# A change to a kernel

A Trainium2 kernel in raw Bass. Each change is traced through the code before it is run; then its result is given, and at the end why.

## The inputs

From the reference program:

~~~python
kernel_name = 'mk_audio_tower_d1_tok_audfeat768_r4_ad7947'
~~~

The reference program's inputs, by name, type and shape:

~~~text
x: float32 [32, 375, 192]
L0_tok_gamma: float32 [192]
L0_tok_beta: float32 [192]
L0_tok_w: float32 [192]
L0_tok_b: float32 [1]
L0_attn_w_qkv: float32 [192, 576]
L0_attn_b_qkv: float32 [576]
L0_attn_w_l: float32 [12, 12]
L0_attn_b_l: float32 [12]
L0_attn_w_w: float32 [12, 12]
L0_attn_b_w: float32 [12]
L0_attn_w_proj: float32 [192, 192]
L0_attn_b_proj: float32 [192]
L0_ffn_router_w: float32 [8, 192]
L0_ffn_Wg: float32 [8, 768, 192]
L0_ffn_Wu: float32 [8, 768, 192]
L0_ffn_Wd: float32 [8, 192, 768]
~~~

## The kernel

This version passes the check below. Parts that the changes do not touch are left out, as marked.

~~~python
import concourse.bass as bass
from concourse import mybir
from contextlib import ExitStack
F32 = mybir.dt.float32
F32R = mybir.dt.float32r
U32 = mybir.dt.uint32
I32 = mybir.dt.int32
ALU = mybir.AluOpType
ACT = mybir.ActivationFunctionType
AX = mybir.AxisListType
B, N, C = 32, 375, 192
KEEP = int(N * 0.7)
H, D = 12, 16
E, F = 8, 768
EPS = 1e-5
SCALE = D ** -0.5
TPP = 3
NP = N // TPP
XW = C + 2
X_RING = 3
AHEAD = 3
TILE = 88
SIZES = [TILE, TILE, KEEP - 2 * TILE]
CH = C // 2
QT = 10
ROWS = H * QT
RT = -(-KEEP // QT)
LAST = KEEP - QT * (RT - 1)
QP = RT * QT
P_RING = 6
Z_RING = 5
CA = 128
CB = C - CA
DUP = CA + 2 * CB
LAG_T = 4
SPLIT = (RT + 1) // 2
HALVES = ((0, SPLIT, 0, SPLIT * QT), (SPLIT, RT - SPLIT, SPLIT * QT, KEEP - SPLIT * QT))
# ... lines 38 to 46 left out
GW = GT * ROWS
BL_ROWS = (CB, CB + 32)
# ... lines 49 to 53 left out
def columns(table, name):
    names = list(table)
    at = sum(table[n] for n in names[:names.index(name)])
    return slice(at, at + table[name])
T = B * KEEP
REGION = -(-T // 128) * 128
TILES = (2 * T + E * 127) // 128
TILES += TILES % 2
SLOTS = -(-(E * REGION + (TILES + 2) * 128) // 128 ** 2) * 128 ** 2
PARTS = 3
PF = F // PARTS
BLANKS = SLOTS // 128 ** 2
PAIRS = TILES // 2 + 1
def build(nc, x, tok, early_w, late_w, WgT, WuT, WdT, out, xs, who, n_rows):
    outer = ExitStack()
    with outer:
# ... lines 70 to 78 left out
        ones = sb("ones", [128, 128])
        upper = sb("upper", [TILE, TILE])
        iota8 = sb("iota8", [TILE, 3, E])
        valid = sb("valid", [TILE, 3, E])
        run = sb("run", [TILE, E])
# ... lines 84 to 103 left out
        qh = alloc(att, "qh", [128, 4, RT * ROWS], F32R)
        kT = alloc(att, "kT", [128, 2 * 4 * KEEP], F32R)
# ... lines 106 to 111 left out
        prob = alloc(att, "prob", [128, P_RING, 3 * TILE])
        wz = alloc(att, "wz", [128, Z_RING, ROWS])
        hnT = alloc(att, "hnT", [128, 3, KEEP], F32R)
        hn = alloc(att, "hn", [TILE, 3, DUP])
        x_in = alloc(att, "x_in", [TILE, 3, XW])
# ... lines 117 to 147 left out
        idc = alloc(att, "idc", [TILE, 3], side="right")
# ... lines 149 to 153 left out
        hres = alloc(att, "hres", [TILE, 3, C], side="right")
        n2 = alloc(att, "n2", [TILE, 3, C], side="right")
# ... lines 156 to 161 left out
        lg = alloc(att, "lg", [TILE, 3, E], side="right")
# ... lines 163 to 173 left out
        slot_u = alloc(att, "slot_u", [TILE, 2, 3], U32, side="right")
        who_out = alloc(att, "who_out", [TILE, 2, 3, 2], U32, side="right")
# ... lines 176 to 193 left out
        dve_passed, pool_passed = sem("dve_passed"), sem("pool_passed")
        pool_c = sem("pool_c")
        consts_ready = sem("consts_ready")
        x_loaded = [sem(f"x_loaded{i}") for i in range(X_RING)]
        tok_loaded = sem("tok_loaded")
        dve_prep, dve_stat, dve_rank, pool_sel = sem("dve_prep"), sem("dve_stat"), sem("dve_rank"), sem("pool_sel")
# ... lines 200 to 203 left out
        prep_ready = sem("prep_ready")
        x_in_loaded = sem("x_in_loaded")
        x_res_loaded, x_res_ready = sem("x_res_loaded"), sem("x_res_ready")
        hn_ready, hnT_psum, hnT_ready = sem("hn_ready"), sem("hnT_psum"), sem("hnT_ready")
# ... lines 208 to 223 left out
        slots_ready, ids_sent = sem("slots_ready"), sem("ids_sent")
        blank_ready = sem("blank_ready")
        ids_zeroed = sem("ids_zeroed")
# ... lines 227 to 245 left out
        class Chain:
            def __init__(self, eng, signal, per):
                self.eng, self.sem, self.per, self.n, self.base = eng, signal, per, 0, 0
            def start(self, n):
                self.base, self.n = n * self.per, 0
            def mark(self, ins):
                self.n += 1
                ins.then_inc(self.sem, 1)
            def sync(self, apart=None):
                if apart is not None:
                    wait_apart(self.eng, self.sem, self.base + self.n, apart)
                else:
                    self.eng.wait_ge(self.sem, self.base + self.n)
            def link(self, ins):
                self.mark(ins)
                self.sync()
            def end(self):
                assert self.n == self.per, (self.n, self.per)
        def wait_apart(eng, signal, value, passed):
            eng.wait_ge(signal, value)
            eng.sem_inc(passed, 1)
        def wait(eng, signal, value):
            if not isinstance(value, int) or value > 0:
                eng.wait_ge(signal, value)
# ... lines 270 to 273 left out
        def batches_ahead(eng, body, between=None):
            for b in range(B):
                body(b, b % 2, b > 0, True, b < B - 1, b < B - 2)
            if between is not None:
                between()
            body(B, B % 2, True, False, False, False)
        def w_blocks(j):
            pairs = []
            for i in range(2):
                pairs.append((lambda w, c=i * DUP: w[:, c:c + CA], w_raw[:, j, i * C:i * C + CA]))
                pairs.append((lambda w, c=i * DUP + CA: w[:, c:c + 2 * CB].rearrange("p (a q) -> p a q", a=2),
                              w_raw[:, j, i * C + CA:i * C + C].unsqueeze(1).to_broadcast([128, 2, CB])))
            pairs.append((lambda w: w[:, 2 * DUP:2 * DUP + C], w_raw[:, j, 2 * C:3 * C]))
            return pairs
# ... lines 288 to 294 stand in the diff
        def lagging(b, r, lag, prev, this):
            if r >= lag:
                return [(b, r - lag)] if this else []
            return [(b - 1, r - lag + RT)] if prev else []
        SCORES, TURNED, VALUES = (0, 1, 5), (2, 3), 4
        def score_bank(r):
# ... lines 301 to 307 left out
        def halves(b, r, step, nxt, this, prev):
            own = [(b, g, j) for (g, j), at in HALF_SLOTS.items() if at[step] == r + RT and this and prev]
            own += [(b, g, j) for g, at in FIRST_HALVES.items() for j in range(2) if at[step] == r and this and not prev]
            return own + [(b + 1, g, j) for (g, j), at in HALF_SLOTS.items() if at[step] == r and nxt]
        def value_steps(b, r, prev, this):
            steps = [(bb, p, r - AV[p]) for bb, p, have in ((b, 0, this), (b - 1, 1, prev)) if have]
            return [(bb, p, s) for bb, p, s in steps if 0 <= s < QUADS]
        def values_over(b, r, prev, this):
            return [(bb, p) for bb, p, have in ((b, 0, this), (b - 1, 1, prev)) if have and r == VALUES_OUT[p]]
        @block.sync
        def _(sp):
            sp.sem_inc(h_stored, 32)
            sp.sem_inc(n_stored, 64)
            xv = x.rearrange("b (p t) c -> p b t c", t=TPP)
            def load_rows(s):
# ... lines 323 to 328 stand in the diff
            sp.dma_start(late[:], late_w).then_inc(w_loaded, 16)
            def load_x(b):
                sp.dma_start(x_in[:, 0:2, :], xs[bass.ds(b * N, 2 * TILE), :].rearrange("(t p) w -> p t w", p=TILE)).then_inc(x_in_loaded, 16)
                sp.dma_start(x_in[0:SIZES[2], 2, :], xs[bass.ds(b * N + 2 * TILE, SIZES[2]), :]).then_inc(x_in_loaded, 16)
            def load_res(b):
                sp.dma_start(x_res[:, 0:2, :], xs[bass.ds(b * N, 2 * TILE), 0:C].rearrange("(t p) w -> p t w", p=TILE)).then_inc(x_res_loaded, 16)
                sp.dma_start(x_res[0:SIZES[2], 2, :], xs[bass.ds(b * N + 2 * TILE, SIZES[2]), 0:C]).then_inc(x_res_loaded, 16)
            def store(b):
                sp.wait_ge(hres_ready, b + 1)
                sp.dma_start(out[bass.ds(b * KEEP, 2 * TILE), :].rearrange("(t p) w -> p t w", p=TILE), hres[:, 0:2, :]).then_inc(h_stored, 16)
                sp.dma_start(out[tok_rows(b, 2), :], hres[0:SIZES[2], 2, :]).then_inc(h_stored, 16)
                sp.wait_ge(n2_ready, b + 1)
                for c, src in ((slice(0, C), slice(0, C)), (slice(C, DUP), slice(CA, C))):
                    sp.dma_start(n_rows[bass.ds(b * KEEP, 2 * TILE), c].rearrange("(t p) w -> p t w", p=TILE), n2[:, 0:2, src]).then_inc(n_stored, 16)
                    sp.dma_start(n_rows[tok_rows(b, 2), c], n2[0:SIZES[2], 2, src]).then_inc(n_stored, 16)
            def chosen(s):
                sp.wait_ge(scattered[s % X_RING], 16 * TPP * (s // X_RING + 1))
# ... lines 346 to 349 left out
            sp.wait_ge(hn_ready, 1)
            load_x(1)
            load_rows(X_RING + 1)
            sp.wait_ge(blank_ready, 1)
            for k in range(BLANKS):
                sp.dma_start(who.rearrange("(k p n) o -> k p n o", p=128, n=128)[k], nobody[:]).then_inc(ids_zeroed, 16)
            sp.dma_start(n_rows[T:T + 128, :], blank[:]).then_inc(ids_zeroed, 16)
            sp.dma_start(out[T:T + 128, :], blank[:, 0:C]).then_inc(ids_zeroed, 16)
            def body(b, odd, prev, this, nxt, nxt2):
                if nxt2:
                    chosen(b + 2)
                    sp.wait_ge(hn_ready, b + 2)
# ... lines 362 to 368 left out
            def load_weights(experts):
                for e in experts:
                    for k in range(2):
                        src = (WgT, WuT)[k][:, e * 2 * F:(e + 1) * 2 * F].rearrange("p (j f) -> p j f", j=2)
                        sp.dma_start(raw3[k][:, 1:3, e, :], src).then_inc(raw_loaded[k][e], 16)
            def heads_over():
                sp.wait_ge(u_psum, 2 * QUADS * B)
                sp.wait_ge(ids_zeroed, 16 * (BLANKS + 2))
# ... lines 377 to 379 left out
            sp.dma_start(wd[:], WdT).then_inc(wd_loaded, 16)
            sp.wait_ge(att_over, 4)
            sp.wait_ge(n_stored, 64 * B + 64)
            sp.wait_ge(h_stored, 32 * B + 32)
            sp.wait_ge(tab_ready, 1)
            sp.wait_ge(ids_sent, 16 * 6 * B)
            def load_who(i, s, n):
                at = sp.value_load(tile_at[0:1, bass.ds(i, 1)], min_val=0, max_val=SLOTS - 128)
                if not isinstance(n, int):
                    sp.wait_ge(who_loaded[s], 16 * n)
                sp.dma_start(who_all[:, bass.ds(2 * i, 2)], who[bass.ds(at, 128), :]).then_inc(who_loaded[s], 16)
# ... lines 391 to 395 left out
            sp.wait_ge(added, 16 * TILES)
        @block.gpsimd
        def _(pool):
            ch = Chain(pool, pool_c, 0)
            ch.link(pool.memset(ident[:], 0.0))
            ch.link(pool.affine_select(out=ident[:], in_=ident[:], compare_op=ALU.not_equal, fill=1.0, base=0,
                                       pattern=[[-1, 128]], channel_multiplier=1))
            ch.link(pool.memset(half[:], -0.5))
            ch.link(pool.memset(earlier[:], 1.0))
            for t in range(TPP):
                ch.link(pool.affine_select(out=earlier[:, t, :].rearrange("p (a q) -> p a q", a=TPP),
                                           in_=earlier[:, t, :].rearrange("p (a q) -> p a q", a=TPP),
                                           compare_op=ALU.is_gt, fill=0.0, base=t,
                                           pattern=[[-1, TPP], [-TPP, NP]], channel_multiplier=TPP))
            ch.link(pool.iota(row0[:], pattern=[[N, B]], base=0, channel_multiplier=0,
                              allow_small_or_imprecise_dtypes=True))
            pool.sem_inc(consts_ready, 1)
            sel_c = Chain(pool, pool_sel, 8)
            def sel_score(s):
                c = sel_c
                c.start(s)
                rstd = xr[:, s % X_RING, :, C + 1]
                wait_apart(pool, dots_ready, s + 1, pool_passed)
                c.link(pool.tensor_scalar(sve[:], rstd, EPS, None, ALU.add))
                c.link(pool.tensor_tensor(sra[:], sve[:], half[0:NP, :], ALU.pow))
                c.link(pool.tensor_tensor(srb[:], sra[:], sra[:], ALU.mult))
                c.mark(pool.tensor_tensor(srb[:], srb[:], sve[:], ALU.mult))
                c.sync(pool_passed)
                c.link(pool.tensor_scalar(srb[:], srb[:], -0.5, 0.5, ALU.mult, ALU.add))
                c.link(pool.tensor_tensor(srb[:], srb[:], sra[:], ALU.mult))
                c.link(pool.tensor_tensor(rstd, srb[:], sra[:], ALU.add))
                c.mark(pool.tensor_tensor(score[:, s % X_RING], dots[:, s % X_RING], rstd, ALU.mult))
                c.sync(pool_passed)
                pool.tensor_scalar(score[:, s % X_RING], score[:, s % X_RING], c0[:, 0:1], None, ALU.add).then_inc(score_ready, 1)
                pool.wait_ge(score_ready, s + 1)
                c.end()
            def scatter(s):
                wait_apart(pool, place_ready, s + 1, pool_passed)
# ... lines 434 to 463 stand in the diff
                ch.link(pool.memset(blank[:], 0.0))
                pool.sem_inc(blank_ready, 1)
                ch.link(pool.iota(base8[:], pattern=[[REGION, E]], base=0, channel_multiplier=0,
                                  allow_small_or_imprecise_dtypes=True))
                ch.link(pool.iota(tix[:], pattern=[[1, 3]], base=-1, channel_multiplier=2,
                                  allow_small_or_imprecise_dtypes=True))
                for n in range(3):
                    ch.link(pool.memset(octal[:, n:n + 1], float(8 ** n)))
                ch.link(pool.memset(sign[0:CB, :], 1.0))
                ch.link(pool.memset(sign[CB:CA, :], -1.0))
                ch.link(pool.memset(kept[0:CB, :], 0.0))
                ch.link(pool.memset(kept[CB:CA, :], 1.0))
                ch.link(pool.memset(upto8[:], 1.0))
# ... lines 477 to 492 stand in the diff
                n = tiles_of(g)
                for j in range(2):
                    pool.tensor_tensor(q_full[:, g % 2, j, 0:n * ROWS].rearrange("p (r h q) -> p r h q", r=n, h=H),
                                       qs[:, j, GT * QT * g:GT * QT * g + QT * n].rearrange("p (r q) -> p r q", r=n).unsqueeze(2).to_broadcast([128, n, H, QT]),
                                       wl[:, j, :].unsqueeze(1).unsqueeze(3).to_broadcast([128, n, H, QT]),
                                       ALU.mult).then_inc(q_full_ready, 1)
                pool.wait_ge(q_full_ready, 2 * k + 2)
            def k_again(b, odd):
                wait_apart(pool, kT_hi, b + 1, pool_passed)
                par = odd * 4 * KEEP
                pool.tensor_copy(kT[0:CB, par + 3 * KEEP:par + 4 * KEEP], kT[0:CB, par + 2 * KEEP:par + 3 * KEEP]).then_inc(kT_again, 1)
# ... lines 504 to 511 left out
            def normalize(b):
                c = norm_c
                c.start(b)
                wait_apart(pool, ve_ready, b + 1, pool_passed)
                c.link(pool.tensor_scalar(ve[:], mv2[:, :, 1], EPS, None, ALU.add))
                c.link(pool.tensor_tensor(ra[:], ve[:], half[0:TILE, :], ALU.pow))
                c.link(pool.tensor_tensor(rb[:], ra[:], ra[:], ALU.mult))
                c.mark(pool.tensor_tensor(rb[:], rb[:], ve[:], ALU.mult))
                c.sync(pool_passed)
                c.link(pool.tensor_scalar(rb[:], rb[:], -0.5, 0.5, ALU.mult, ALU.add))
                c.link(pool.tensor_tensor(rb[:], rb[:], ra[:], ALU.mult))
                c.link(pool.tensor_tensor(rb[:], rb[:], ra[:], ALU.add))
                wait(pool, n2T_psum, b)
                wait_apart(pool, n_stored, 64 * b + 64, pool_passed)
                for t in range(3):
                    ins = pool.tensor_scalar(n2[:, t, :], hres[:, t, :], mv2[:, t, 0:1], rb[:, t:t + 1], ALU.subtract, ALU.mult)
# ... lines 528 to 577 stand in the diff
            def gather(i, s, n):
                pool.wait_ge(who_loaded[s], 16 * n + 16)
                wait(pool, xgT_psum, i - 1)
                pool.tensor_copy(from_row[:, s:s + 1], who_all[:, bass.ds(2 * i, 1)]).then_inc(index_ready, 1)
            def gather_go(i, s, n):
                pool.indirect_dma_start(out=xg[:, s, :], out_offset=None, in_=n_rows,
                                        in_offset=bass.IndirectOffsetOnAxis(ap=from_row[:, s:s + 1], axis=0)).then_inc(xg_loaded[s], 16)
            def add(i, s):
                wait(pool, added, 16 * i)
                pool.tensor_copy(to_row[:, s:s + 1], who_all[:, bass.ds(2 * i, 1)]).then_inc(index_ready, 1)
            def add_go(i, s):
                pool.indirect_dma_start(out=out, out_offset=bass.IndirectOffsetOnAxis(ap=to_row[:, s:s + 1], axis=0),
                                        in_=yo[:, s, :], in_offset=None, compute_op=ALU.add).then_inc(added, 16)
            def step(i, s, n):
                gather(i, s, n)
                wait_apart(pool, index_ready, 2 * i - 2, pool_passed)
# ... lines 594 to 596 left out
                wait_apart(pool, y_ready, i - 2, pool_passed)
                add_go(i - 3, 1 - s)
            for i in range(3):
                gather(i, i % 2, i // 2)
                wait_apart(pool, index_ready, i + 1, pool_passed)
# ... lines 602 to 606 left out
            for i in range(TILES - 3, TILES):
                add(i, i % 2)
                pool.wait_ge(index_ready, TILES + i + 1)
                wait_apart(pool, y_ready, i + 1, pool_passed)
                add_go(i, i % 2)
        @block.scalar
        def _(act):
            def wide(s):
                act.wait_ge(score_ready, s + 1)
                wait(act, rows_ready, s)
                nc.scalar.activation(sc_wide[:], score[:, s % X_RING].unsqueeze(2).to_broadcast([NP, TPP, NP]), ACT.Copy).then_inc(wide_ready, 1)
            def hnT_out(b):
                act.wait_ge(hnT_psum, b + 1)
                for j in range(2):
                    ins = nc.scalar.activation(hnT[:, 2 * j, :], bank[6 + j][:, 0:KEEP], ACT.Copy)
                ins.then_inc(hnT_hi, 1)
            def q_out(b):
                act.wait_ge(q_psum, b + 1)
                wait(act, q_full_ready, 2 * NG * b)
                for j in range(2):
                    ins = nc.scalar.activation(qs[:, j, 0:KEEP], bank[6 + j][:, 0:KEEP], ACT.Identity, bias=bqk[:, j:j + 1], scale=SCALE)
                ins.then_inc(qs_ready, 1)
            def k_out(b, odd):
                act.wait_ge(k_psum, b + 1)
                for j in range(2):
                    ins = nc.scalar.activation(kT[:, odd * 4 * KEEP + 2 * j * KEEP:odd * 4 * KEEP + (2 * j + 1) * KEEP], bank[6 + j][:, 0:KEEP],
                                               ACT.Identity, bias=bqk[:, 2 + j:3 + j])
                ins.then_inc(kT_hi, 1)
# ... lines 635 to 639 left out
            def q_hi(b, g, j):
# ... lines 641 to 643 left out
                wait(act, s_psum, (b - 1) * RT + GT * g + tiles_of(g))
                nc.scalar.activation(qh[:, 2 * j, g * GW:g * GW + n], q_full[:, g % 2, j, 0:n], ACT.Copy).then_inc(qh_hi, 1)
            def exp_out(b, r):
                act.wait_ge(max_done, b * RT + r + 1)
                wait(act, t_psum, b * RT + r - P_RING + 1)
                nc.scalar.activation(prob[0:ROWS, (b * RT + r) % P_RING, 0:KEEP], score_bank(r)[0:ROWS, 0:KEEP], ACT.Exp,
                                     bias=nmax[0:ROWS, r:r + 1], accum_out=zsum[0:ROWS, r:r + 1]).then_inc(exp_done, 1)
            def mix_scaled(b, r):
                act.wait_ge(rz_ready, b * RT + r + 1)
                wait(act, t_psum, b * RT + r - Z_RING + 1)
                nc.scalar.activation(wz[:, (b * RT + r) % Z_RING, :], mix, ACT.Copy, scale=rz[:, r:r + 1]).then_inc(wz_ready, 1)
            def p_out(b, r):
                n, half = queries_of(r), half_of(r)
                act.wait_ge(t_psum, b * RT + r + 1)
                if r == HALVES[half][0]:
                    wait(act, u_psum, QUADS * (2 * (b - 1) + half + 1))
# ... lines 660 to 665 left out
            def body(b, odd, prev, this, nxt, between={}):
                for r in range(RT):
# ... lines 668 to 685 left out
                    for bb, q in lagging(b, r, 1, prev, this):
                        mix_scaled(bb, q)
                    for bb, g, j in halves(b, r, 0, nxt, this, prev):
                        q_hi(bb, g, j)
            wide(0)
            act.wait_ge(w_loaded, 32)
            act.wait_ge(bq_ready, 1)
            for j in range(2):
                for dst, src in w_blocks(j):
                    ins = nc.scalar.activation(dst(wq[:, 2 * j]), src, ACT.Copy)
            ins.then_inc(w_hi_ready, 1)
# ... lines 697 to 709 stand in the diff
                for e in experts:
                    for k in range(2):
                        act.wait_ge(raw_loaded[k][e], 16)
                        nc.scalar.activation(w3[k][:, 0, e, :], raw3[k][:, 1, e, :], ACT.Copy).then_inc(first_hi, 1)
                        wait(act, rest_split, 2 * e + k - 1)
                        nc.scalar.activation(hh[:, k, :].bitcast(F32R), raw3[k][:, 2, e, :], ACT.Copy, scale=sign[:, 0:1]).then_inc(rest_hi, 1)
            batches(act, body, {N2T: lambda: round_weights((0, 1)), ROUTE + 3: lambda: round_weights((2,))})
            act.wait_ge(ed_ready, B)
            act.sem_inc(att_over, 1)
# ... lines 719 to 721 left out
            def x_hi_out(i, s):
                act.wait_ge(xgT_psum, i + 1)
                wait(act, gu_psum, PARTS * (i - 1))
                nc.scalar.activation(x_hi[:, s], bank[6][:, 0:256].rearrange("p (j q) -> p j q", j=2), ACT.Copy).then_inc(x_hi_ready, 1)
            def gate(i, k):
                act.wait_ge(gu_psum, PARTS * i + k + 1)
                wait(act, hh_ready, PARTS * (i - 1) + k + 1)
                nc.scalar.activation(sg[:, k * PF:(k + 1) * PF], bank[k][:, 0:PF], ACT.Silu).then_inc(silu_done, 1)
            def hT_out(i):
                act.wait_ge(hT_psum, i + 1)
                wait(act, y_psum, i)
# ... lines 733 to 753 left out
        def _(pe):
            pe.wait_ge(consts_ready, 1)
# ... lines 756 to 760 left out
            def hnT_in(b):
                pe.wait_ge(hn_ready, b + 1)
                wait(pe, pos_used, b - 1)
# ... lines 764 to 767 left out
                ins.then_inc(hnT_psum, 1)
            HN_PRODUCTS = ((0, 0), (0, 1), (1, 0), (2, 2), (3, 2))
            def qk_in(b, which, signal):
                for c in range(2):
                    at = which * DUP + c * CA
# ... lines 773 to 784 left out
            def scores(b, r, odd):
# ... lines 786 to 789 left out
                wait(pe, exp_done, b * RT + r - 2)
# ... lines 791 to 795 left out
            def mix_turn(b, r):
                n = queries_of(r)
                pe.wait_ge(wz_ready, b * RT + r + 1)
                wait(pe, p_ready, b * RT + r - 1)
# ... lines 800 to 804 left out
            def av(b, p, s, odd):
                first, count, at, n = HALVES[p]
                pe.wait_ge(v_ready, b + 1)
                pe.wait_ge(p_ready, b * RT + first + count)
                if s == 0:
                    wait(pe, oT_ready, 2 * b + p)
# ... lines 811 to 838 left out
            def pos_in(b):
                pe.wait_ge(oh_ready, b + 1)
                pe.matmul(bank[7][0:TILE, 0:3 * E], upper[:], ohs[:].rearrange("p t e -> p (t e)"), start=True, stop=True)
                pe.matmul(bank[7][0:TILE, 3 * E:6 * E], ones[0:TILE, 0:TILE], ohs[:].rearrange("p t e -> p (t e)"), start=True, stop=True).then_inc(pos_psum, 1)
            def body(b, odd, prev, this, nxt, between={}):
                for r in range(RT):
# ... lines 845 to 850 left out
                    if b + AHEAD < B and r == TURN:
                        wait(pe, oT_ready, 2 * b)
                        turn_scores(b + AHEAD, VALUES)
                    if b + AHEAD < B and r == AV[0]:
                        pe.wait_ge(place_ready, b + AHEAD + 1)
# ... lines 856 to 865 left out
                    if prev and r == PROJ:
# ... lines 867 to 869 left out
                    if nxt and r == VV:
                        if prev:
                            pe.wait_ge(hres_ready, b)
                        else:
                            pe.wait_ge(kT_ready, b + 2)
                        v_in(b + 1)
                    if prev and r == N2T:
                        if nxt:
                            pe.wait_ge(v_ready, b + 2)
                        n2T_in(b - 1)
# ... lines 880 to 885 stand in the diff
            pe.wait_ge(prep_ready, 2)
            pe.wait_ge(w_loaded, 32)
            hnT_in(0)
            pe.wait_ge(w_lo_ready, 1)
            pe.wait_ge(hnT_ready, 1)
            qk_in(0, 0, q_psum)
# ... lines 892 to 897 left out
            pe.wait_ge(place_ready, AHEAD)
            batches(pe, body)
            pe.wait_ge(pos_psum, B)
            pe.sem_inc(att_over, 1)
# ... lines 902 to 910 left out
            def x_turn(i, s, n):
                pe.wait_ge(xg_loaded[s], 16 * n + 16)
                wait(pe, x_lo_ready, i)
# ... lines 914 to 916 left out
            def gate_up(i, s, k, at):
                pe.wait_ge(x_lo_ready, i + 1)
                wait(pe, hh_ready, PARTS * (i - 1) + k + 1)
# ... lines 920 to 925 left out
            def h_turn(i, s):
                pe.wait_ge(hh_ready, PARTS * i + PARTS)
                wait(pe, hT_ready, i)
# ... lines 929 to 931 left out
            def down(i, at):
                pe.wait_ge(hT_ready, i + 1)
                wait(pe, y_ready, i)
# ... lines 935 to 941 left out
            def pair(n, first, last):
                at = experts(n)
                for s in range(2):
# ... lines 945 to 948 left out
                    gate_up(i, s, 1, at[s])
                    if not (last and s == 1):
                        x_turn(i + 1, 1 - s, n + s)
                    gate_up(i, s, 2, at[s])
                    if not (first and s == 0):
                        down(i - 1, at[s - 1])
            x_turn(0, 0, 0)
            pair(0, True, False)
            with pe.Fori(1, TILES // 2 - 1) as n:
                pair(n, False, False)
            pair(TILES // 2 - 1, False, True)
            h_turn(TILES - 1, 1)
            down(TILES - 1, experts(TILES // 2)[-1])
# ... lines 962 to 979 stand in the diff
            ch.link(dve.tensor_tensor(c0[:], c1[:], tok_b, ALU.add))
            ch.link(dve.tensor_tensor(gw[:], gamma, tok_w, ALU.mult))
            stat_c = Chain(dve, dve_stat, 3 * TPP - 1)
            rank_c = Chain(dve, dve_rank, 2 * TPP)
            def row_stats(s):
                stat_c.start(s)
                dve.wait_ge(x_loaded[s % X_RING], 16 * (s // X_RING + 1))
                for t in range(TPP):
                    stat_c.mark(dve.bn_stats(stats[:, t, :], xr[:, s % X_RING, t, 0:C]))
            def row_means(s):
                stat_c.sync(dve_passed)
                for t in range(TPP):
                    stat_c.mark(dve.bn_aggr(xr[:, s % X_RING, t, C:XW], stats[:, t, :]))
            def row_dots(s):
                stat_c.sync()
                wait(dve, dots_ready, s)
# ... lines 996 to 1002 left out
            def count_above(s, t, at):
                if t == 0:
                    rank_c.start(s)
                    wait(dve, place_ready, s)
                    dve.wait_ge(rows_ready, s + 1)
                rank_c.sync()
                rank_c.mark(dve.tensor_scalar(junk[:, 0, :], bank[at][0:NP, 0:N], score[:, s % X_RING, t:t + 1], 0.0, ALU.is_gt, ALU.add,
                                              accum_out=above[:, t:t + 1]))
            def count_equal(s, t, at):
                rank_c.mark(dve.scalar_tensor_tensor(out=junk[:, 1, :], in0=bank[at][0:NP, 0:N], scalar=score[:, s % X_RING, t:t + 1],
                                                     in1=earlier[:, t, :], op0=ALU.is_equal, op1=ALU.mult, accum_out=equal[:, t:t + 1]))
            def find_place(s):
                rank_c.sync(dve_passed)
# ... lines 1016 to 1021 stand in the diff
                dve.tensor_tensor(hnT[CB:CA, 2, :], bank[7][CB:CA, 0:KEEP], hnT[CB:CA, 2, :].bitcast(F32), ALU.subtract).then_inc(hnT_ready, 1)
            def q_lo(b, g, j):
                k = b * NG + g
                n = tiles_of(g) * ROWS
                rows, at = (slice(0, CA), slice(0, CB))[j], slice(g * GW, g * GW + n)
                dve.wait_ge(qh_hi, 2 * k + j + 1)
                dve.tensor_tensor(qh[rows, 2 * j + 1, at], q_full[rows, g % 2, j, 0:n], qh[rows, 2 * j, at].bitcast(F32),
                                  ALU.subtract).then_inc(qh_lo, 1)
            def k_lo(b, odd):
                dve.wait_ge(kT_hi, b + 1)
                par = odd * 4 * KEEP
                for j, rows, to, hi in ((0, slice(0, CA), 1, 0), (1, slice(CB, CA), 2, 2)):
                    ins = dve.scalar_tensor_tensor(out=kT[rows, par + to * KEEP:par + (to + 1) * KEEP], in0=bank[6 + j][rows, 0:KEEP],
                                                   scalar=bqk[rows, 2 + j:3 + j],
                                                   in1=kT[rows, par + hi * KEEP:par + (hi + 1) * KEEP].bitcast(F32),
                                                   op0=ALU.add, op1=ALU.subtract)
                ins.then_inc(kT_ready, 1)
            def v_out(b, odd):
                dve.wait_ge(v_psum, b + 1)
                wait(dve, u_psum, 2 * QUADS * (b - 1))
                for t in range(3):
                    n = SIZES[t]
                    ins = dve.tensor_tensor(vp[0:n, odd, t, :, 0:D], bank[6 + t // 2][0:n, (t % 2) * C:(t % 2) * C + C].rearrange("p (h d) -> p h d", h=H),
                                            bv[0:n, :].rearrange("p (h d) -> p h d", h=H), ALU.add)
                ins.then_inc(v_ready, 1)
            def row_max(b, r):
                dve.wait_ge(s_psum, b * RT + r + 1)
                dve.tensor_reduce(nmax[0:ROWS, r:r + 1], score_bank(r)[0:ROWS, 0:KEEP], AX.X, ALU.max, negate=True).then_inc(max_done, 1)
# ... lines 1050 to 1052 left out
            def oT_out(b, p):
                first, count, at, n = HALVES[p]
                dve.wait_ge(u_psum, QUADS * (2 * b + p + 1))
                wait(dve, proj_psum, b)
                dve.tensor_copy(oT[:, :, at:at + n], bank[VALUES][:, 0:QUADS * n].rearrange("p (k q) -> p k q", k=QUADS)).then_inc(oT_ready, 1)
# ... lines 1058 to 1070 left out
            def norm_out(b):
# ... lines 1072 to 1079 left out
                dve.sem_inc(ve_ready, 1)
# ... lines 1081 to 1090 left out
            def route_rank(b):
# ... lines 1092 to 1096 left out
                dve.sem_inc(dl_ready, 1)
                c.mark(dve.tensor_copy(ixf[:], ix[:, :, 0:2]))
            def route_hot(b):
# ... lines 1100 to 1106 left out
                dve.sem_inc(oh_ready, 1)
            def route_weights(b):
# ... lines 1109 to 1111 left out
                wait(dve, ids_sent, 16 * 6 * b)
# ... lines 1113 to 1116 left out
            def slot_out(b):
# ... lines 1118 to 1124 left out
                dve.sem_inc(pos_used, 1)
            def slot_pick(b):
# ... lines 1127 to 1131 left out
                dve.tensor_scalar(idc[:], idc[:], float(KEEP), None, ALU.add).then_inc(slots_ready, 1)
                c.end()
            def body(b, odd, prev, this, nxt, between={}):
                for r in range(RT):
# ... lines 1136 to 1143 left out
                    if nxt and r == HNT + 1:
                        hnT_lo(b + 1)
                    if b + AHEAD < B and r == STATS:
                        row_stats(b + AHEAD)
                    if b + AHEAD < B and r == MEANS:
                        row_means(b + AHEAD)
                    if b + AHEAD < B and r == DOTS:
                        row_dots(b + AHEAD)
                    if b + AHEAD < B and 0 <= r - RANK < 2 * TPP:
                        (count_above, count_equal)[(r - RANK) % 2](b + AHEAD, (r - RANK) // 2, VALUES)
                    if b + AHEAD < B and r == RANK + 2 * TPP - 1:
                        find_place(b + AHEAD)
                    if nxt and r == KK + 1:
                        k_lo(b + 1, 1 - odd)
# ... lines 1158 to 1168 stand in the diff
                        route_rank(b - 1)
                    if prev and r == ROUTE + 3:
                        route_hot(b - 1)
                    if prev and r == ROUTE + 5:
                        route_weights(b - 1)
                    if prev and r == POS + 1:
                        slot_out(b - 1)
                    if prev and r == POS + 2:
                        slot_pick(b - 1)
            def choose(s):
                for t in range(TPP):
# ... lines 1180 to 1209 stand in the diff
                for e in experts:
                    for k in range(2):
                        dve.wait_ge(first_hi, 2 * e + k + 1)
                        dve.tensor_tensor(w3[k][:, 1, e, :], raw3[k][:, 1, e, :], raw3[k][:, 0, e, :], ALU.subtract).then_inc(first_split, 1)
                        dve.wait_ge(rest_hi, 2 * e + k + 1)
                        dve.scalar_tensor_tensor(out=w3[k][:, 2, e, :], in0=raw3[k][:, 2, e, :], scalar=kept[:, 0:1], in1=hh[:, k, :],
                                                 op0=ALU.mult, op1=ALU.add).then_inc(rest_split, 1)
# ... lines 1217 to 1223 stand in the diff
            L(dve.tensor_scalar(cnti[:], cnt[:], 127.0, None, ALU.add))
            L(dve.tensor_scalar(cnti[:], cnti[:], 7, None, ALU.logical_shift_right))
            L(dve.tensor_copy(cntf[:], cnti[:]))
            L(dve.tensor_scalar(jump[:], cntf[:], -128.0, float(REGION), ALU.mult, ALU.add))
            L(dve.tensor_tensor(sums[:], upto8[:], cntf[0:PAIRS, :].unsqueeze(1).to_broadcast([PAIRS, E, E]), ALU.mult))
            L(dve.tensor_reduce(upto[:], sums[:], AX.X, ALU.add))
# ... lines 1230 to 1232 left out
            L(dve.tensor_tensor(te[:], te[:], octal[:], ALU.mult))
            L(dve.tensor_reduce(cols[:, 0:1], te[:], AX.X, ALU.add))
            L(dve.tensor_tensor(ge[:], ge[:], jump[0:PAIRS, :].unsqueeze(1).to_broadcast([PAIRS, 3, E]), ALU.mult))
            L(dve.tensor_reduce(ta[:], ge[:], AX.X, ALU.add))
            L(dve.scalar_tensor_tensor(out=cols[:, 1:3], in0=tix[:, 1:3], scalar=128.0, in1=ta[:, 1:3], op0=ALU.mult, op1=ALU.add))
            dve.sem_inc(tab_cols, 1)
# ... lines 1239 to 1245 left out
            def x_lo_out(i, s):
                dve.wait_ge(x_hi_ready, i + 1)
                dve.tensor_tensor(x_lo[:, s], bank[6][:, 0:256].rearrange("p (j q) -> p j q", j=2), x_hi[:, s].bitcast(F32),
                                  ALU.subtract).then_inc(x_lo_ready, 1)
            def mult(i, s, k):
                dve.wait_ge(silu_done, PARTS * i + k + 1)
                wait(dve, hT_psum, i - 1)
                dve.tensor_tensor(hh[:, s, k * PF:(k + 1) * PF], sg[:, k * PF:(k + 1) * PF], bank[k][:, PF:2 * PF], ALU.mult).then_inc(hh_ready, 1)
            def y_out(i, s, n):
                dve.wait_ge(y_psum, i + 1)
                dve.wait_ge(who_loaded[s], 16 * n + 16)
                wait(dve, added, 16 * i - 16)
                dve.tensor_scalar(yo[:, s, :], bank[7][:, 0:C], who_all[:, bass.ds(2 * i + 1, 1)].bitcast(F32), None, ALU.mult).then_inc(y_ready, 1)
# ... lines 1259 to 1275 left out
def kernel(x, L0_tok_gamma, L0_tok_beta, L0_tok_w, L0_tok_b, L0_attn_w_qkv, L0_attn_b_qkv, L0_attn_w_l,
# ... lines 1277 to 1311 left out
    ins = [nc.dram_tensor(name, a.shape, mybir.dt.from_np(a.dtype), kind="ExternalInput").ap() for name, a in arrays.items()]
    out = nc.dram_tensor("out", (T + 128, C), F32, kind="ExternalOutput").ap()
    xs = nc.dram_tensor("xs", (B * N, XW), F32, kind="Internal").ap()
    who = nc.dram_tensor("who", (SLOTS, 2), U32, kind="Internal").ap()
# ... lines 1316 to 1319 left out
~~~

## The check

Each version is built for the chip and then run in the instruction-level simulator with its race detector on. The run must end, and the outputs must be finite and agree with the reference within bounds. A version can fail by a data race, a semaphore race, a deadlock, NaN or inf, wrong values, a read of memory that it has not written, or a refusal by the build. The simulator fills memory that was never written with NaN and refuses most reads of bytes that still belong to an earlier tile.

## Change 1, to the kernel above

~~~diff
--- before.py
+++ after.py
@@ -288,7 +288,7 @@
         def tok_rows(b, t):
             return bass.ds(b * KEEP + TILE * t, SIZES[t])
         PROJ, N2T, ROUTE, POS = 9, 17, 19, 24
-        HN, HNT, QQ, KK, VV = 0, 1, 3, 5, 11
+        HN, HNT, QQ, KK, VV = 19, 1, 3, 5, 11
         AV = (19, 5)
         VALUES_OUT = (23, 8)
         STATS, MEANS, DOTS, WIDE, TURN, RANK = 3, 4, 5, 9, 12, 13
@@ -323,6 +323,7 @@
                 sp.dma_start(xr[:, s % X_RING, :, 0:C], xv[:, s]).then_inc(x_loaded[s % X_RING], 16)
             load_rows(0)
             sp.dma_start(tokp[:], tok).then_inc(tok_loaded, 16)
+            sp.wait_ge(x_loaded[0], 16)
             load_rows(1)
             sp.dma_start(early[:], early_w).then_inc(w_loaded, 16)
             load_rows(2)
@@ -434,30 +435,31 @@
                 for t in range(TPP):
                     pool.indirect_dma_start(out=xs, out_offset=bass.IndirectOffsetOnAxis(ap=place[:, s % X_RING, t:t + 1], axis=0),
                                             in_=xr[:, s % X_RING, t, :], in_offset=None).then_inc(scattered[s % X_RING], 16)
-            for s in range(AHEAD):
-                sel_score(s)
-            scatter(0)
+            sel_score(0)
             ch.link(pool.memset(qs[:], 0.0))
             ch.link(pool.memset(zsum[:], 1.0))
             ch.link(pool.memset(rz[:], 1.0))
-            ch.link(pool.memset(hres[:], 0.0))
-            ch.link(pool.memset(n2[:], 0.0))
-            ch.link(pool.memset(lg[:], 0.0))
+            scatter(0)
+            pool.sem_inc(prep_ready, 1)
+            for s in range(1, AHEAD):
+                sel_score(s)
             scatter(1)
-            ch.link(pool.memset(ones[:], 1.0))
-            ch.link(pool.affine_select(out=upper[:], in_=ones[0:TILE, 0:TILE], compare_op=ALU.is_gt, fill=0.0,
-                                       base=0, pattern=[[1, TILE]], channel_multiplier=-1))
-            ch.link(pool.iota(iota8[:], pattern=[[0, 3], [1, E]], base=0, channel_multiplier=0,
-                              allow_small_or_imprecise_dtypes=True))
-            ch.link(pool.memset(valid[:], 1.0))
-            ch.link(pool.affine_select(out=valid[:], in_=valid[:], compare_op=ALU.is_gt, fill=0.0, base=KEEP,
-                                       pattern=[[-TILE, 3], [0, E]], channel_multiplier=-1))
-            ch.link(pool.iota(run[:], pattern=[[REGION, E]], base=0, channel_multiplier=0,
-                              allow_small_or_imprecise_dtypes=True))
-            ch.link(pool.iota(idc[:], pattern=[[TILE, 3]], base=0, channel_multiplier=1,
-                              allow_small_or_imprecise_dtypes=True))
-            pool.sem_inc(prep_ready, 1)
-            scatter(2)
+            def route_consts():
+                ch.link(pool.memset(hres[:], 0.0))
+                ch.link(pool.memset(n2[:], 0.0))
+                ch.link(pool.memset(lg[:], 0.0))
+                ch.link(pool.memset(ones[:], 1.0))
+                ch.link(pool.affine_select(out=upper[:], in_=ones[0:TILE, 0:TILE], compare_op=ALU.is_gt, fill=0.0,
+                                           base=0, pattern=[[1, TILE]], channel_multiplier=-1))
+                ch.link(pool.iota(iota8[:], pattern=[[0, 3], [1, E]], base=0, channel_multiplier=0,
+                                  allow_small_or_imprecise_dtypes=True))
+                ch.link(pool.memset(valid[:], 1.0))
+                ch.link(pool.affine_select(out=valid[:], in_=valid[:], compare_op=ALU.is_gt, fill=0.0, base=KEEP,
+                                           pattern=[[-TILE, 3], [0, E]], channel_multiplier=-1))
+                ch.link(pool.iota(run[:], pattern=[[REGION, E]], base=0, channel_multiplier=0,
+                                  allow_small_or_imprecise_dtypes=True))
+                ch.link(pool.iota(idc[:], pattern=[[TILE, 3]], base=0, channel_multiplier=1,
+                                  allow_small_or_imprecise_dtypes=True))
             def later_consts():
                 ch.link(pool.iota(nobody[:, :, 0], pattern=[[1, 128]], base=T, channel_multiplier=0))
                 ch.link(pool.memset(nobody[:, :, 1], 0))
@@ -477,16 +479,6 @@
                 ch.link(pool.affine_select(out=upto8[:], in_=upto8[:], compare_op=ALU.is_ge, fill=0.0, base=0,
                                            pattern=[[1, E], [-1, E]], channel_multiplier=0))
                 pool.sem_inc(consts_ready, 1)
-            def hn_make(b):
-                wait(pool, hnT_psum, b)
-                wait_apart(pool, x_in_loaded, 32 * b + 32, pool_passed)
-                for t in range(3):
-                    n = SIZES[t]
-                    for to, of in ((slice(0, C), slice(0, C)), (slice(C, DUP), slice(CA, C))):
-                        ins = pool.tensor_scalar(hn[0:n, t, to], x_in[0:n, t, of], x_in[0:n, t, C:C + 1], x_in[0:n, t, C + 1:C + 2],
-                                                 ALU.subtract, ALU.mult)
-                ins.then_inc(hn_ready, 1)
-                pool.wait_ge(hn_ready, b + 1)
             def q_scaled(b, g):
                 k = b * NG + g
                 wait(pool, qh_lo, 2 * (k - 1))
@@ -528,50 +520,54 @@
                 ins.then_inc(n2_ready, 1)
                 pool.wait_ge(n2_ready, b + 1)
                 c.end()
-            def send_ids(b):
+            def send_ids(b, first, count):
                 wait_apart(pool, slots_ready, b + 1, pool_passed)
-                for t in range(3):
+                for i in range(first, first + count):
+                    t, k = i // 2, i % 2
                     n = SIZES[t]
-                    for k in range(2):
-                        pool.indirect_dma_start(out=who, out_offset=bass.IndirectOffsetOnAxis(ap=slot_u[0:n, k, t:t + 1], axis=0),
-                                                in_=who_out[0:n, k, t, :], in_offset=None).then_inc(ids_sent, 16)
+                    pool.indirect_dma_start(out=who, out_offset=bass.IndirectOffsetOnAxis(ap=slot_u[0:n, k, t:t + 1], axis=0),
+                                            in_=who_out[0:n, k, t, :], in_offset=None).then_inc(ids_sent, 16)
             norm_c = Chain(pool, pool_norm, 7)
             def body(b, odd, prev, this, nxt, nxt2):
+                sent = b >= 2
+                if sent:
+                    send_ids(b - 2, 0, 3)
                 if nxt:
                     pool.wait_ge(qs_ready, b + 2)
                     q_scaled(b + 1, 0)
                     k_again(b + 1, 1 - odd)
                 if b + AHEAD < B:
                     sel_score(b + AHEAD)
+                if sent:
+                    send_ids(b - 2, 3, 2)
                 if nxt:
                     q_scaled(b + 1, 1)
+                if sent:
+                    send_ids(b - 2, 5, 1)
                 if prev:
                     normalize(b - 1)
                 if nxt:
                     q_scaled(b + 1, 2)
                 if this:
                     residual(b)
-                if nxt2:
-                    hn_make(b + 2)
                 if b + AHEAD < B:
                     scatter(b + AHEAD)
                 if nxt:
                     q_scaled(b + 1, 3)
-                if prev:
-                    if b == 1:
-                        pool.wait_ge(ids_zeroed, 16 * (BLANKS + 2))
-                    send_ids(b - 1)
-            hn_make(0)
+                if b == 1:
+                    pool.wait_ge(ids_zeroed, 16 * (BLANKS + 2))
             pool.wait_ge(w_loaded, 32)
             pool.wait_ge(qs_ready, 1)
             q_scaled(0, 0)
             k_again(0, 0)
             q_scaled(0, 1)
-            hn_make(1)
+            scatter(2)
             for g in range(2, NG):
                 q_scaled(0, g)
+            route_consts()
             later_consts()
             batches_ahead(pool, body)
+            send_ids(B - 1, 0, 6)
             pool.wait_ge(ids_sent, 16 * 6 * B)
             pool.sem_inc(att_over, 1)
             pool.wait_ge(att_over, 4)
@@ -697,13 +693,13 @@
             for s in range(1, AHEAD):
                 wide(s)
             act.wait_ge(prep_ready, 2)
-            hnT_out(0)
-            q_out(0)
-            k_out(0, 0)
             for row in BL_ROWS:
                 ins = nc.scalar.activation(qh[row:row + 1, 3, :].rearrange("p (r h q) -> p r h q", r=RT, h=H),
                                            blr[row:row + 1, :].unsqueeze(1).unsqueeze(3).to_broadcast([1, RT, H, QT]), ACT.Copy)
             ins.then_inc(bl_hi, 1)
+            hnT_out(0)
+            q_out(0)
+            k_out(0, 0)
             for j in range(2):
                 q_hi(0, 0, j)
             def round_weights(experts):
@@ -880,6 +876,8 @@
                     if prev and r == ROUTE:
                         route_in(b - 1)
                     if prev and r == POS:
+                        if b == 1:
+                            pe.wait_ge(consts_ready, 2)
                         pos_in(b - 1)
             for s in range(AHEAD):
                 turn_scores(s, (*TURNED, VALUES)[s])
@@ -962,18 +960,9 @@
         @block.vector
         def _(dve):
             dve.sem_inc(pos_used, 1)
+            ch = Chain(dve, dve_prep, 0)
             dve.memset(vp[:], 0.0)
-            dve.memset(prob[:], 0.0)
-            dve.memset(qh[CB:CA, 3, :].bitcast(F32), 0.0)
-            ch = Chain(dve, dve_prep, 0)
-            ch.mark(dve.memset(kT[CB:CA, :].bitcast(F32), 0.0))
-            ch.sync()
-            dve.memset(prob[96:128, :, 0:KEEP], 1.0)
-            for parity in range(2):
-                at = (4 * parity + 3) * KEEP
-                for row in BL_ROWS:
-                    ins = dve.memset(kT[row:row + 1, at:at + KEEP].bitcast(F32), 1.0)
-            ins.then_inc(prep_ready, 1)
+            ch.mark(dve.memset(prob[:], 0.0))
             gamma, beta, tok_w, tok_b = (tokp[:, columns(TOK, n)] for n in TOK)
             dve.wait_ge(tok_loaded, 16)
             ch.link(dve.scalar_tensor_tensor(out=junk[:, 0, 0:C], in0=beta, scalar=1.0, in1=tok_w, op0=ALU.mult, op1=ALU.mult, accum_out=c1[:]))
@@ -1016,6 +1005,15 @@
                 rank_c.end()
                 dve.scalar_tensor_tensor(out=place[:, s % X_RING], in0=above[:], scalar=row0[:, s:s + 1], in1=equal[:],
                                          op0=ALU.add, op1=ALU.add).then_inc(place_ready, 1)
+            def hn_make(b):
+                wait(dve, hnT_psum, b)
+                dve.wait_ge(x_in_loaded, 32 * b + 32)
+                for t in range(3):
+                    n = SIZES[t]
+                    for to, of in ((slice(0, C), slice(0, C)), (slice(C, DUP), slice(CA, C))):
+                        ins = dve.tensor_scalar(hn[0:n, t, to], x_in[0:n, t, of], x_in[0:n, t, C:C + 1], x_in[0:n, t, C + 1:C + 2],
+                                                ALU.subtract, ALU.mult)
+                ins.then_inc(hn_ready, 1)
             def hnT_lo(b):
                 dve.wait_ge(hnT_hi, b + 1)
                 dve.tensor_tensor(hnT[:, 1, :], bank[6][:, 0:KEEP], hnT[:, 0, :].bitcast(F32), ALU.subtract)
@@ -1158,11 +1156,15 @@
                     for bb, g, j in halves(b, r, 1, nxt, this, prev):
                         q_lo(bb, g, j)
                     if prev and r == PROJ + 1:
+                        if b == 1:
+                            dve.wait_ge(consts_ready, 2)
                         hres_out(b - 1)
                     if prev and r == PROJ + 2:
                         norm_out(b - 1)
                     if nxt and r == VV + 1:
                         v_out(b + 1, 1 - odd)
+                    if b + 2 < B and r == HN:
+                        hn_make(b + 2)
                     if prev and r == ROUTE + 1:
                         route_out(b - 1)
                     if prev and r == ROUTE + 2:
@@ -1180,30 +1182,43 @@
                     count_above(s, t, (*TURNED, VALUES)[s])
                     count_equal(s, t, (*TURNED, VALUES)[s])
                 find_place(s)
-            for s in range(AHEAD):
+            def first_rows(s):
                 row_stats(s)
                 row_means(s)
                 row_dots(s)
+            first_rows(0)
+            dve.memset(qh[CB:CA, 3, :].bitcast(F32), 0.0)
+            ch.mark(dve.memset(kT[CB:CA, :].bitcast(F32), 0.0))
+            ch.sync()
             dve.wait_ge(consts_ready, 1)
             choose(0)
+            dve.memset(prob[96:128, :, 0:KEEP], 1.0)
+            for parity in range(2):
+                at = (4 * parity + 3) * KEEP
+                for row in BL_ROWS:
+                    ins = dve.memset(kT[row:row + 1, at:at + KEEP].bitcast(F32), 1.0)
+            ins.then_inc(prep_ready, 1)
+            for s in range(1, AHEAD):
+                first_rows(s)
             dve.wait_ge(w_loaded, 32)
             dve.tensor_scalar(bqk[:, 0:2], bqk[:, 0:2], SCALE, None, ALU.mult).then_inc(bq_ready, 1)
+            choose(1)
             dve.wait_ge(w_hi_ready, 1)
             for j in range(2):
                 for dst, src in w_blocks(j):
                     ins = dve.tensor_tensor(dst(wq[:, 2 * j + 1]), src, dst(wq[:, 2 * j]).bitcast(F32), ALU.subtract)
             ins.then_inc(w_lo_ready, 1)
-            for s in range(1, AHEAD):
-                choose(s)
-            dve.wait_ge(prep_ready, 2)
-            hnT_lo(0)
-            k_lo(0, 0)
-            v_out(0, 0)
+            hn_make(0)
+            choose(2)
             dve.wait_ge(bl_hi, 1)
             low = BL_ROWS[1]
             dve.tensor_tensor(qh[low:low + 1, 3, :].rearrange("p (r h q) -> p r h q", r=RT, h=H),
                               blr[low:low + 1, :].unsqueeze(1).unsqueeze(3).to_broadcast([1, RT, H, QT]),
                               qh[low:low + 1, 3, :].bitcast(F32).rearrange("p (r h q) -> p r h q", r=RT, h=H), ALU.subtract).then_inc(bl_ready, 1)
+            hnT_lo(0)
+            hn_make(1)
+            k_lo(0, 0)
+            v_out(0, 0)
             for j in range(2):
                 q_lo(0, 0, j)
             def split(experts):
@@ -1217,7 +1232,6 @@
             batches(dve, body, {PROJ + 3: lambda: split((0, 1))})
             dve.wait_ge(slots_ready, B)
             dve.sem_inc(att_over, 1)
-            dve.wait_ge(consts_ready, 2)
             tb_c = Chain(dve, dve_tab, 0)
             L = tb_c.link
             L(dve.tensor_tensor(cnt[:], run[:], base8[:], ALU.subtract))
~~~

### Trace

1. The diff, in order.
   - `HN` goes from 0 to 19.
   - SP gains a wait on `x_loaded[0]`.
   - The Pool prologue is reordered. `hres`, `n2`, `lg`, `ones`, `upper`, `iota8`, `valid`, `run` and `idc` move to `route_consts`, and `prep_ready` is raised earlier.
   - `hn_make` leaves Pool for DVE, touching `hn`, `x_in`, `hn_ready`, `hnT_psum` and `x_in_loaded`.
   - `send_ids` is cut in pieces 3+2+1 and runs one body later.
   - ACT writes the `qh` bias rows before `hnT_out(0)`.
   - PE and DVE gain `consts_ready` 2 waits at `b == 1`.
   - The DVE memsets and first rows are reordered, and DVE loses its `prep_ready` 2 wait and its tail `consts_ready` 2 wait.

2. Does the start form a cycle?
   - SP issues rows 0 and `tokp`, waits 16, then issues rows 1, early, rows 2 and late. Nothing feeds back into that wait, and the next target on `x_loaded[0]` is 32.
   - DVE runs `first_rows(0)`, so `dots_ready` is 1. Pool runs `sel_score(0)`, ACT `wide(0)`, PE `turn_scores(0)`, DVE `choose(0)`, so `place_ready` is 1 and Pool's `scatter(0)` goes.
   - `choose(0)` needs `consts_ready` 1 and not `prep_ready`. Both `prep_ready` increments follow it, and no wait in this loop needs them.

3. Next, rows 1 and 2.
   - DVE's `first_rows(1)` and `first_rows(2)` come before `choose(1)`, so Pool's `sel_score(1)` and `sel_score(2)` finish.
   - ACT needs `bq_ready`, raised before `choose(1)`, then runs `wide(1)`. PE turns row 1, `choose(1)` gives `place_ready` 2, and `scatter(1)` goes.
   - `hn_make(0)` needs `x_in_loaded` 32. The SP lines that issue `load_x(0)` are left out; its data depends on `scatter(0)`. Even a `chosen(1)` there would be met, since `choose(1)` precedes `hn_make(0)`.

4. `hn_make(1)` waits for `hnT_psum` 1 and `x_in_loaded` 64.
   - PE reaches `hnT_in(0)` after `turn_scores(2)`, `prep_ready` 2 and `hn_ready` 1.
   - SP issues `load_x(1)` after `hn_ready` 1, before its `blank_ready` wait. Both waits are met.
   - `hnT_lo(0)` stands before `hn_make(1)`, so PE's q products can start.

5. Pool's late constants and body 0.
   - Pool's `scatter(2)` needs `place_ready` 3. DVE's `choose(2)` follows `hn_make(0)` and needs only `rows_ready` 3 from the other engines, so that is met.
   - `q_scaled(0, 2)` waits for `qh_lo` 2, from `q_lo(0, 0, j)` at the end of the DVE prologue. `q_scaled(0, 3)` waits for 4, from group 1; its step in `FIRST_HALVES` is left out, but its tiles are needed long before tile 19.
   - Pool then raises `blank_ready`, and SP fills `who` and enters body 0. There `chosen(2)` and `hn_ready` 2 are met, so `load_x(2)` can feed DVE's `hn_make(2)` at r = 19. Had it stood at r = 0, DVE would have blocked before group 1; at 19 the chain is open.

6. `hn_make` in steady state.
   - In body b, `hn_make(b + 2)` waits for `hnT_psum` b+2, raised by `hnT_in(b + 1)` at PE step 1 of the same body.
   - `scatter(b + 2)` stands in Pool body b−1 and needs `find_place` at r = 18 of DVE body b−1.
   - The last call is body 29, for batch 31. Two in the prologue plus 30 gives 32.
   - SP overwrites `x_in` only after `hn_ready`, which sits on the last of six operations; the Trainium skill's DVE page describes one in-order queue. PE has read `hn` before its rewrite, by `hnT_psum`.
   - The operands are SBUF fp32 starting at partition 0 with [P, 1] scalars, which the Vector engine takes. The removed self-wait `hn_ready` b+1 guarded no later DVE reader of `hn`.

7. Does anything touch the delayed constants early?
   - `hres` is first written by `hres_out(0)` in DVE body 1 at r = 10, behind the new `consts_ready` 2 wait.
   - `lg`, `iota8`, `valid`, `idc` and `run` belong to the route and table stages, after it. `n2` is written by Pool itself after linked memsets, and PE's read stands behind `normalize(0)`.
   - `upper` and `ones` are read in `pos_in(0)` behind PE's new wait. `later_consts` follows `route_consts`, and each operation is linked, so value 2 covers all of them.
   - The tail's `base8`, `upto8`, `octal` and `tix` are covered because DVE has already passed value 2 in body 1. The wait removed there was redundant.

8. The removed DVE `prep_ready` 2.
   - Pool's half now covers `qs`, `zsum` and `rz`. ACT waits for 2 before `q_out(0)` and all exp work. DVE reaches `rz` only through ACT's and PE's signals, which follow that wait.
   - The bias rows of `qh`: the DVE memset of plane 3 precedes the marked `kT` memset, which is synced, and then `prep_ready`. ACT writes them after it, and DVE subtracts after `bl_hi`.

9. DVE overwrites without a gap.
   - `prob` is zeroed under `ch.mark` and rows 96:128 are set to one after `ch.sync()`. `kT` rows 64 and 96 are set after the same sync.
   - `vp` precedes the marked `prob` memset, and `v_out(0)` is far later.
   - `junk`: `find_place(0)` syncs the rank chain before `first_rows(1)`. Whether `row_dots(2)` writes `junk` before `choose(1)` is in left-out lines, so this cannot be decided; the order of `row_dots` then `count_above` existed before with `choose(0)`.

10. `send_ids`.
    - Body b ≥ 2 sends indices 0–2, 3–4 and 5 of batch b−2, so (t, k) covers all six pairs once. Body 32 sends batch 30, and the tail sends 31. The total is 6·32 = 192 DMAs, matching `16 * 6 * B`.
    - DVE's `route_weights(b - 1)` at r = 24 waits for 96(b−1), that is, through batch b−2. Pool's sends precede `normalize(b - 1)`. Between the pieces Pool needs `qs_ready` b+2, `kT_hi`, `dots_ready`, and `qh_lo` 8(b+1) for `q_scaled(b + 1, 1)`, which is group 3 of batch b. Its tiles are needed by about 21, so it closes before 24.
    - Body 2, the first sender, follows the `ids_zeroed` wait at the end of body 1. `who_out` is rewritten only after `ids_sent`.

11. Weighing. No printed line gives a cycle, an early read or a wrong count. The riskiest new access is DVE's write of `hn` at step 19, closed by `wait(dve, hnT_psum, b)` and `dve.wait_ge(x_in_loaded, 32 * b + 32)`. What remains open is the unprinted slot tables and the lines of `row_dots`. The forecast is a pass.

Verdict before the run: it passes the check (chance of passing: 82 in 100).

### Result

The version passed the check.

## Why change 1 passed

A near version deadlocked:

~~~text
DeadlockException: Deadlock detected!
simulate(): machine quiescent with 27 timeline(s) still parked — deadlock:
  core 0 I-12831: parked on SemWait { wait: SyncWait { sync_type: semaphore, id: 114, ant_name: Some("wide_ready"), wait_mode: sem_ge_imm, wait_value: Some(2), wait_reg: None }, receive_overhead_ns: 29 }
  core 0 I-29569: parked on SemWait { wait: SyncWait { sync_type: semaphore, id: 115, ant_name: Some("rows_ready"), wait_mode: sem_ge_imm, wait_value: Some(2), wait_reg: None }, receive_overhead_ns: 11 }
[cut]
~~~

From that version to this one:

~~~diff
--- before.py
+++ after.py
@@ -1201,7 +1201,7 @@
             for s in range(1, AHEAD):
                 first_rows(s)
-            choose(1)
             dve.wait_ge(w_loaded, 32)
             dve.tensor_scalar(bqk[:, 0:2], bqk[:, 0:2], SCALE, None, ALU.mult).then_inc(bq_ready, 1)
+            choose(1)
             dve.wait_ge(w_hi_ready, 1)
             for j in range(2):
~~~

The riskiest place is the DVE prologue, where `choose(1)` needs a row that ACT must widen. By the printed code, ACT runs `wide(0)`, then stops at `act.wait_ge(w_loaded, 32)` and `act.wait_ge(bq_ready, 1)`. Only after rounding the weights does it run `wide(s)` for s = 1 and 2. DVE raises `bq_ready` with the scaling of `bqk`. In `count_above`, `choose(1)` waits for `rows_ready` 2.

The passing order scales `bqk` first, so ACT can reach `wide(1)`, PE can turn the row, and DVE's wait is met. The near version put `choose(1)` before that line. DVE then waited for `rows_ready` 2, PE for `wide_ready` 2, and ACT for `bq_ready` 1, which only the stopped DVE could raise.

The message prints the first two waits, with values 2 and 2. ACT's wait is in the cut part, so that leg comes from the code, and attributing the two printed ids to PE and DVE is likely rather than shown. The rule that decides it comes from the code: each engine meets its own waits in order, so an increment behind a wait cannot help satisfy that wait.

On a chip. No chip run of this version is shown, and a pass in the simulator leaves that open.

The trace in hindsight. The forecast was right. Step 3 decided it: "ACT needs `bq_ready`, raised before `choose(1)`" is the very order that the near version broke. The pass agrees with step 5's reading of the first bodies and step 10's sending schedule, neither of which deadlocked. It also settles step 9's open doubt about `junk`, as far as the simulator's race detector goes. Steps 3 and 5 leaned on left-out SP lines for `load_x(0)` and `load_x(2)`, and step 5 on the unprinted slot tables. The closing step named `hn` as the riskiest access, though step 3 had already closed the tighter place.

To carry over. When prologue work is reordered on one engine, trace each wait in the moved call through the other engines' program order. Confirm that every increment this engine owes them, here `bq_ready`, stands before that wait.
